# A change to a kernel

A Trainium2 kernel in raw Bass. Each change is traced through the code before it is run; then its result is given, and at the end why.

## The inputs

The reference program's inputs, by name, type and shape:

~~~text
x: float32 [128, 128, 256]
adj: float32 [128, 128]
L0_gnn_w_qkv: float32 [256, 768]
L0_gnn_w_proj: float32 [256, 256]
L0_gnn_b_proj: float32 [256]
L0_gnn_ln_gamma: float32 [256]
L0_gnn_ln_beta: float32 [256]
L1_gnn_Wq: float32 [256, 256]
L1_gnn_Wk: float32 [256, 256]
L1_gnn_Wv: float32 [256, 256]
L2_gnn_W: float32 [256, 256]
L2_gnn_a: float32 [512, 1]
L2_gnn_beta: float32 [1]
L3_gnn_weight: float32 [256, 256]
L3_gnn_bias: float32 [256]
~~~

## The kernel

This version passes the check below. Parts that the changes do not touch are left out, as marked.

~~~python
import numpy as np
import concourse.bass as bass
from concourse import mybir
from contextlib import ExitStack
def gnn_stack(nc, x, adj, adj_t, w_qkv, w_proj, b_proj, gamma, beta_ln, w_q, w_k, w_v_t,
              w_gat, a_gat, beta_gat, w_out, b_out, out):
    f32 = mybir.dt.float32
    f32r = mybir.dt.float32r
    bf16 = mybir.dt.bfloat16
    ALU = mybir.AluOpType
    ACT = mybir.ActivationFunctionType
    AX = mybir.AxisListType
    B, N, D = x.shape
    H = 8
    HD = D // H
    C = D // 128
    PAIRS = B // 2
    RG = 128 // HD
    HC = H // RG
    W33 = HD + 1
    SCALE = float(HD) ** -0.5
    EPS = 1e-5
    MASKED = -1e30
    STREAMS = 6
    x_pairs = x.rearrange("(t b) n d -> t n b d", b=2)
    out_pairs = out.rearrange("(t b) n d -> t n b d", b=2)
    ctx = ExitStack()
    with ctx:
        def sb(name, shape, dt=f32):
            return ctx.enter_context(nc.sbuf_tensor(name, shape, dt))
        def sem(name):
            return ctx.enter_context(nc.semaphore(name))
        def parts(name, shape):
            return [sb(f"{name}_{part}", shape, f32r) for part in ("hi", "lo")]
        adj_sb = sb("adj_sb", [128, N])
        adj_t_sb = sb("adj_t_sb", [128, N])
        w_qkv_sb = sb("w_qkv_sb", [128, C, 3 * D])
# ... lines 38 to 49 left out
        w_qk_p = parts("w_qk", [128, C, D])
        a_gat_bc = sb("a_gat_bc", [128, 2, D])
        b_proj_bc = sb("b_proj_bc", [128, D])
        gamma_bc = sb("gamma_bc", [128, D])
# ... lines 54 to 72 left out
        NORMS = 5
        LN_O = 4
# ... lines 75 to 80 left out
        h_t = [parts(f"h_t{k}", [128, C, 2 * N]) for k in range(3)]
        h_t1_full = sb("h_t1_full", [128, C, 2 * N])
# ... lines 83 to 85 left out
        BC = 2 * HC
# ... lines 87 to 97 left out
        rel = sb("rel", [128, 2, N])
        rel_sq = sb("rel_sq", [128, 2, N])
        sum_sq = sb("sum_sq", [128, 2])
        inv_norm = sb("inv_norm", [128, 2])
        hw = sb("hw", [128, 2, D])
        s_prod = sb("s_prod", [128, 2, 2, D])
        s_sb = sb("s_sb", [128, 2, 2])
        e_sum = sb("e_sum", [128, 2, N])
        e_leaky = sb("e_leaky", [128, 2, N])
        e_mask = sb("e_mask", [128, 2, N])
        e_neg_max = sb("e_neg_max", [128, 2])
        att = sb("att", [128, 2, N])
        att_sum = sb("att_sum", [128, 2])
# ... lines 111 to 117 left out
        mid = ctx.enter_context(nc.psum_tensor("mid", [128, BC, 512], f32))
        bank4 = ctx.enter_context(nc.psum_tensor("bank4", [128, 512], f32))
        bank5 = ctx.enter_context(nc.psum_tensor("bank5", [128, 512], f32))
        bank6 = ctx.enter_context(nc.psum_tensor("bank6", [128, 512], f32))
        bank7 = ctx.enter_context(nc.psum_tensor("bank7", [128, 512], f32))
# ... lines 123 to 135 left out
        h_hi_ready = [sem(f"h_hi_ready{k}") for k in range(3)]
        h_lo_ready = [sem(f"h_lo_ready{k}") for k in range(3)]
        xb_ready, h1_full_ready = sem("xb_ready"), sem("h1_full_ready")
        q_psum, k_psum, v0_psum = sem("q_psum"), sem("k_psum"), sem("v0_psum")
        q_ready, k_ready, v0_ready = sem("q_ready"), [sem(f"k_ready{i}") for i in range(2)], sem("v0_ready")
# ... lines 141 to 145 left out
        o_res_ready, o_gam_ready, x1_ready = sem("o_res_ready"), sem("o_gam_ready"), sem("x1_ready")
        g_psum, g_ready, v1_psum, v1_ready = sem("g_psum"), sem("g_ready"), sem("v1_psum"), sem("v1_ready")
        rel_psum, rel_ready, rel_sq_ready = sem("rel_psum"), sem("rel_ready"), sem("rel_sq_ready")
        sum_sq_psum, sum_sq_ready, inv_norm_ready = sem("sum_sq_psum"), sem("sum_sq_ready"), sem("inv_norm_ready")
        rel_v_psum, x2_ready = sem("rel_v_psum"), sem("x2_ready")
        hw_psum, hw_ready, s_ready = sem("hw_psum"), sem("hw_ready"), sem("s_ready")
        s2_psum, e_sum_ready, e_leaky_ready, e_mask_ready, e_max_ready = (
            sem("s2_psum"), sem("e_sum_ready"), sem("e_leaky_ready"), sem("e_mask_ready"), sem("e_max_ready"))
        att_ready, att_inv_ready, att_norm_ready, att_t_psum, att_t_ready = (
            sem("att_ready"), sem("att_inv_ready"), sem("att_norm_ready"), sem("att_t_psum"), sem("att_t_ready"))
        u_psum, u_exp_ready, x2_exp_ready, x3_ready, x3b_ready = (
            sem("u_psum"), sem("u_exp_ready"), sem("x2_exp_ready"), sem("x3_ready"), sem("x3b_ready"))
        shift3_ready, h3_ready, y_t_psum, y_hi_ready, y_lo_ready, y_psum, x4_ready = (
            sem("shift3_ready"), sem("h3_ready"), sem("y_t_psum"), sem("y_hi_ready"), sem("y_lo_ready"),
            sem("y_psum"), sem("x4_ready"))
        block = ctx.enter_context(nc.Block())
        def done(p, n=1):
            return (p + 1) * n
        def wait_before(eng, s, p, n=1):
            if not isinstance(p, int) or p > 0:
                eng.wait_ge(s, p * n)
        def streams(t):
            return [0 <= t - s < PAIRS for s in range(STREAMS)]
        def run(eng, step):
            for t in range(STREAMS):
                step(t, t % 2, streams(t))
            with eng.Fori(STREAMS, PAIRS - 1, 2) as t:
                step(t, 0, [True] * STREAMS)
                step(t + 1, 1, [True] * STREAMS)
            for t in range(PAIRS, PAIRS + STREAMS - 1):
                step(t, t % 2, streams(t))
        def both(row):
            return row[:].unsqueeze(1).to_broadcast([128, 2, row.shape[-1]])
        CONSTS = [
            (adj_sb, adj),
            (w_q_sb, w_q.rearrange("(c p) n -> p c n", p=128)),
            (w_k_sb, w_k.rearrange("(c p) n -> p c n", p=128)),
            (w_qkv_sb, w_qkv.rearrange("(c p) n -> p c n", p=128)),
            (adj_t_sb, adj_t),
            (w_proj_sb, w_proj.rearrange("(c p) n -> p c n", p=128)),
            (w_v_sb, w_v_t.rearrange("(c p) n -> p c n", p=128)),
# ... lines 187 to 191 left out
            (b_out_bc, b_out.partition_broadcast(128)),
            (a_gat_bc, a_gat.partition_broadcast(128)),
            (beta_gat_bc, beta_gat.partition_broadcast(128)),
        ]
        ALL_CONSTS = 16 * len(CONSTS)
        SPLIT = [(w_qkv_sb, w_qkv_p), (w_proj_sb, w_proj_p), (w_v_sb, w_v_p), (w_gat_sb, w_gat_p),
                 (w_out_sb, w_out_p), (w_qk_sb, w_qk_p)]
        def keys_apart(eng, p, half):
            eng.wait_ge(k_psum, done(p))
            for r in range(half * RG // 2, (half + 1) * RG // 2):
                at = slice(r * HD, (r + 1) * HD)
                dst, src = k_diag[at, :, r, :], bank6[at, :].rearrange("p (h n) -> p h n", h=HC)
                last = eng.tensor_copy(dst, src) if half else eng.activation(dst, src, ACT.Copy)
            last.then_inc(k_ready[half], 1)
        @block.sync
        def _(sp):
            for i in range(2):
                sp.dma_start(x0[:, i], x_pairs[i]).then_inc(x_in[i], 16)
            for dst, src in CONSTS:
                sp.dma_start(dst[:], src).then_inc(const_in, 16)
            def step(t, par, load, store):
                p1, p5 = t - 1, t - 5
                peeled = isinstance(t, int)
                if load:
                    sp.wait_ge(z_ready[0], done(p1))
                    sp.wait_ge(xb_ready, done(p1))
                    sp.dma_start(x0[:, 1 - par], x_pairs[p1 + 2] if peeled else x_pairs[bass.ds(p1 + 2, 1)][0])\
                      .then_inc(x_in[1 - par], 16)
                if store:
                    sp.wait_ge(x4_ready, done(p5))
                    sp.dma_start(out_pairs[p5] if peeled else out_pairs[bass.ds(p5, 1)][0],
                                 x4[:, 1 - par]).then_inc(x_out[1 - par], 16)
            for t in range(STREAMS):
# ... lines 225 to 230 left out
            for i in range(2):
                sp.wait_ge(x_out[i], 16 * (PAIRS // 2))
        @block.tensor
        def _(pe):
            def product(dst, lhs_t, rhs, pick_l, pick_r):
                terms = [(c, a, b) for c in range(C) for a, b in ((0, 0), (0, 1), (1, 0))]
                for n, (c, a, b) in enumerate(terms):
                    last = pe.matmul(dst, pick_l(lhs_t[a], c), pick_r(rhs[b], c),
                                     start=n == 0, stop=n == len(terms) - 1)
                return last
            def transposes(dst, src, k):
                for b in range(2):
                    for c in range(C):
                        last = pe.transpose(dst[:, (c * 2 + b) * N:(c * 2 + b + 1) * N],
                                            src[:, b, c * 128:(c + 1) * 128], ident[:])
                last.then_inc(h_t_psum[k], 1)
            def rows(dst, h, w, w0, signal):
                for b in range(2):
                    last = product(dst[:, b * D:(b + 1) * D], h, w,
                                   lambda a, c: a[:, c, b * N:(b + 1) * N], lambda a, c: a[:, c, w0:w0 + D])
                last.then_inc(signal, 1)
            def columns(dst, w, w0, h, signal):
                for j in range(C):
                    last = product(dst[:, j * 2 * N:(j + 1) * 2 * N], w, h,
                                   lambda a, c: a[:, c, w0 + j * 128:w0 + (j + 1) * 128], lambda a, c: a[:, c])
                last.then_inc(signal, 1)
# ... lines 257 to 266 left out
            def step(t, par, on):
# ... lines 268 to 271 left out
                def transpose_probs(s):
                    pe.wait_ge(probs_ready, done(p2, BC) - (BC - 1 - s))
                    for r in range(RG):
                        last = pe.transpose(mid[:, s, r * N:(r + 1) * N], probs[:, s, r], ident[:])
                    last.then_inc(probs_t_psum, 1)
                def scores(b):
                    for hc in range(HC):
                        s = b * HC + hc
                        pe.matmul(mid[:, s], ident_b[:], mask_b[:].unsqueeze(1).to_broadcast([128, RG, N]),
                                  start=True, stop=False)
                        last = pe.matmul(mid[:, s], q_t[:, par, hc, b * N:(b + 1) * N],
                                         k_diag[:, hc, :, b * N:(b + 1) * N], start=False, stop=True)
                    last.then_inc(scores_psum, 1)
                def heads_times_values(b):
                    pe.wait_ge(probs_t_ready, done(p2, BC) - HC * (1 - b))
                    for h in range(H):
                        last = pe.matmul(mid[:, b, h * W33:(h + 1) * W33], probs_t[:, b * HC + h // RG, h % RG],
                                         v0[:, par, b, h], start=True, stop=True)
                    last.then_inc(heads_psum, 1)
# ... lines 291 to 296 left out
                if front:
                    pe.wait_ge(h_hi_ready[0], done(p1))
                    pe.wait_ge(h_lo_ready[0], done(p1))
                    if on_before[3]:
                        wait_before(pe, x2_ready, p3, 2)
                    elif on_before[1]:
                        wait_before(pe, k_ready[0], p1)
                        wait_before(pe, k_ready[1], p1)
                    columns(bank6, w_qkv_p, 0, h_t[0], q_psum)
                if relation:
# ... lines 307 to 311 left out
                    last.then_inc(o_psum, 1)
                if front:
                    pe.wait_ge(q_ready, done(p1))
                    rows(bank6, h_t[0], w_qkv_p, 2 * D, v0_psum)
                if gat:
                    pe.wait_ge(z_ready[2], done(p4))
                    wait_before(pe, x3_ready, p4)
                    transposes(bank4, z[2], 2)
                if middle:
                    wait_before(pe, o_lo_ready, p2)
                    wait_before(pe, o_ready, p2)
                    scores(1)
                if middle:
                    transpose_probs(0)
                if last_layer:
                    pe.wait_ge(h3_ready, done(p5))
                    if on_before[0]:
                        pe.wait_ge(h_lo_ready[0], done(p1))
                    elif on_before[3]:
                        wait_before(pe, v1_ready, p3)
                    else:
                        wait_before(pe, x4_ready, p5)
                    for c in range(C):
                        for b in range(2):
                            last = pe.matmul(bank7[:, (c * 2 + b) * N:(c * 2 + b + 1) * N],
                                             h3[:, b, c * 128:(c + 1) * 128], adj_t_sb[:], start=True, stop=True)
                    last.then_inc(y_t_psum, 1)
                if middle:
                    transpose_probs(1)
                if gat:
                    pe.wait_ge(h_hi_ready[2], done(p4))
                    pe.wait_ge(h_lo_ready[2], done(p4))
                    rows(bank4, h_t[2], w_gat_p, 0, hw_psum)
                if front:
                    pe.wait_ge(v0_ready, done(p1))
                    columns(bank6, w_qkv_p, D, h_t[0], k_psum)
                if relation:
                    pe.wait_ge(z_ready[1], done(p3))
                    wait_before(pe, sum_sq_ready, p3)
                    transposes(bank5, z[1], 1)
                if last_layer:
                    pe.wait_ge(y_hi_ready, done(p5))
                    pe.wait_ge(y_lo_ready, done(p5))
                    rows(bank7, y_t, w_out_p, 0, y_psum)
                if middle:
                    transpose_probs(2)
                if gat:
                    pe.wait_ge(s_ready, done(p4, 4))
                    pe.wait_ge(hw_ready, done(p4))
                    for b in range(2):
                        last = pe.transpose(bank4[:, 256 + b * N:256 + (b + 1) * N],
                                            s_sb[:, b, 1:2].to_broadcast([128, 128]), ident[:])
                    last.then_inc(s2_psum, 1)
                if middle:
                    transpose_probs(3)
                if relation:
                    pe.wait_ge(h_hi_ready[1], done(p3))
                    pe.wait_ge(h_lo_ready[1], done(p3))
                    columns(bank5, w_qk_p, 0, h_t[1], g_psum)
                if relation:
                    if last_layer:
                        pe.wait_ge(x4_ready, done(p5))
                    elif entry or on_before[0]:
                        pe.wait_ge(h_lo_ready[0], done(p1))
                    rows(bank7, h_t[1], w_v_p, 0, v1_psum)
                if relation:
                    pe.wait_ge(g_ready, done(p3))
                    for b in range(2):
                        for c in range(C):
                            last = pe.matmul(bank5[:, b * N:(b + 1) * N], h_t1_full[:, c, b * N:(b + 1) * N],
                                             g_t[:, c, b * N:(b + 1) * N], start=c == 0, stop=c == C - 1)
                    last.then_inc(rel_psum, 1)
                if middle:
                    heads_times_values(0)
                if gat:
                    pe.wait_ge(att_norm_ready, done(p4, 2))
                    for b in range(2):
                        last = pe.transpose(bank4[:, b * N:(b + 1) * N], att_norm[:, b], ident[:])
                    last.then_inc(att_t_psum, 1)
                if relation:
                    if front:
                        pe.wait_ge(k_ready[0], done(p1))
                        pe.wait_ge(k_ready[1], done(p1))
                    elif on_before[3]:
                        wait_before(pe, x2_ready, p3, 2)
                    pe.wait_ge(v1_ready, done(p3))
                    pe.wait_ge(rel_ready, done(p3))
                    for b in range(2):
                        last = pe.matmul(bank6[:, b * D:(b + 1) * D], rel[:, b], v1[:, b], start=True, stop=True)
                    last.then_inc(rel_v_psum, 1)
                if gat:
                    pe.wait_ge(att_t_ready, done(p4))
                    for b in range(2):
                        last = pe.matmul(bank4[:, b * D:(b + 1) * D], att_t[:, b], hw[:, b], start=True, stop=True)
                    last.then_inc(u_psum, 1)
                if relation:
                    pe.wait_ge(rel_sq_ready, done(p3))
                    for b in range(2):
                        last = pe.matmul(bank5[:, 256 + b:257 + b], rel_sq[:, b], ones[:], start=True, stop=True)
                    last.then_inc(sum_sq_psum, 1)
                if middle:
                    heads_times_values(1)
                if entry:
                    pe.wait_ge(z_ready[0], done(p0))
                    if relation:
                        pe.wait_ge(v1_ready, done(p3))
                    elif on_before[0]:
                        wait_before(pe, h_lo_ready[0], p0)
                    transposes(bank7, z[0], 0)
                if middle:
                    for b in range(2):
                        pe.wait_ge(o_heads_ready, done(p2, 2) - (1 - b))
                        for c in range(C):
                            last = pe.transpose(mid[:, 2, (b * C + c) * N:(b * C + c + 1) * N],
                                                o_heads[:, b, c * 128:(c + 1) * 128], ident[:])
                    last.then_inc(o_t_psum, 1)
            run(pe, step)
        @block.scalar
        def _(act):
            act.wait_ge(const_in, ALL_CONSTS)
            for w, (hi, _) in SPLIT[:-1]:
                act.activation(hi[:], w[:], ACT.Copy).then_inc(w_hi_ready, 1)
            act.wait_ge(folded, 1)
            act.activation(w_qk_sb[:], bank4[:], ACT.Copy).then_inc(folded_ready, 1)
            act.activation(w_qk_p[0][:], bank4[:], ACT.Copy).then_inc(w_hi_ready, 1)
            def step(t, par, on):
                p0, p1, p2, p3, p4, p5 = [t - s for s in range(STREAMS)]
                entry, front, middle, relation, gat, last_layer = on
                def relu_hi(k, p, bank, users):
                    act.wait_ge(h_t_psum[k], done(p))
                    for psum in users:
                        wait_before(act, psum, p)
                    act.activation(h_t[k][0][:], bank[:], ACT.Relu).then_inc(h_hi_ready[k], 1)
                def exps(s):
                    if s % 2 == 0:
                        act.wait_ge(max_ready, done(p2, 2) - (1 - s // 2))
                    wait_before(act, probs_t_psum, p2, BC)
                    for r in range(RG):
                        last = act.activation(probs[:, s, r], mid[:, s, r * N:(r + 1) * N], ACT.Exp,
                                              bias=neg_max[:, s, r:r + 1])
                    last.then_inc(probs_ready, 1)
                def copy_probs_t(s):
                    act.wait_ge(probs_t_psum, done(p2, BC) - (BC - 1 - s))
                    wait_before(act, heads_psum, p2, 2)
                    act.activation(probs_t[:, s], mid[:, s], ACT.Copy).then_inc(probs_t_ready, 1)
                if front:
                    act.wait_ge(q_psum, done(p1))
                    act.activation(q_t[:, 1 - par], bank6[:], ACT.Copy, scale=SCALE).then_inc(q_ready, 1)
                if middle:
                    exps(0)
                if gat:
                    relu_hi(2, p4, bank4, [hw_psum])
                if last_layer:
                    act.wait_ge(shift3_ready, done(p5))
                    wait_before(act, y_t_psum, p5)
                    for b in range(2):
                        last = act.activation(h3[:, b], x3_up[:, 1 - par, b], ACT.Relu, bias=shift3[:, b:b + 1],
                                              scale=rstd[:, 3, b:b + 1])
                    last.then_inc(h3_ready, 1)
                if front:
                    act.wait_ge(v0_psum, done(p1))
                    act.activation(v0[:, 1 - par, :, :, 0:HD], bank6[:].rearrange("p (b h d) -> p b h d", b=2, h=H),
                                   ACT.Copy).then_inc(v0_ready, 1)
                if middle:
                    exps(1)
                if last_layer:
                    act.wait_ge(y_t_psum, done(p5))
                    wait_before(act, y_psum, p5)
                    act.activation(y_t[0][:], bank7[:], ACT.Copy).then_inc(y_hi_ready, 1)
                if middle:
                    copy_probs_t(0)
                if middle:
                    copy_probs_t(1)
                if gat:
                    act.wait_ge(hw_psum, done(p4))
                    act.activation(hw[:], bank4[:], ACT.Copy).then_inc(hw_ready, 1)
                if middle:
                    exps(2)
                if relation:
                    relu_hi(1, p3, bank5, [v1_psum])
                    wait_before(act, rel_psum, p3)
                    act.activation(h_t1_full[:], bank5[:], ACT.Relu).then_inc(h1_full_ready, 1)
                if middle:
                    exps(3)
                if gat:
                    act.wait_ge(s2_psum, done(p4))
                    for b in range(2):
                        act.activation(e_sum[:, b], bank4[:, 256 + b * N:256 + (b + 1) * N], ACT.Identity,
                                       bias=s_sb[:, b, 0:1]).then_inc(e_sum_ready, 1)
                if middle:
                    copy_probs_t(2)
                if middle:
                    copy_probs_t(3)
                if relation:
                    act.wait_ge(g_psum, done(p3))
                    act.activation(g_t[:], bank5[:], ACT.Copy).then_inc(g_ready, 1)
                if front:
                    keys_apart(act, p1, 0)
                if relation:
                    act.wait_ge(v1_psum, done(p3))
                    act.activation(v1[:], bank7[:], ACT.Copy).then_inc(v1_ready, 1)
                if gat:
                    act.wait_ge(e_max_ready, done(p4))
                    wait_before(act, att_norm_ready, p4, 2)
                    for b in range(2):
                        act.activation(att[:, b], e_mask[:, b], ACT.Exp, bias=e_neg_max[:, b:b + 1],
                                       accum_out=att_sum[:, b:b + 1]).then_inc(att_ready, 1)
                if gat:
                    act.wait_ge(att_t_psum, done(p4))
                    act.activation(att_t[:], bank4[:, 0:2 * N], ACT.Copy).then_inc(att_t_ready, 1)
                if gat:
                    act.wait_ge(u_psum, done(p4))
                    wait_before(act, x2_exp_ready, p4)
                    act.activation(u_exp[:].rearrange("p b d -> p (b d)"), bank4[:], ACT.Exp).then_inc(u_exp_ready, 1)
                if entry:
                    relu_hi(0, p0, bank7, [k_psum])
                if middle:
                    act.wait_ge(o_t_psum, done(p2))
                    act.activation(o_t[0][:], mid[:, 2], ACT.Copy).then_inc(o_hi_ready, 1)
            run(act, step)
        @block.vector
        def _(dve):
            dve.wait_ge(const_in, ALL_CONSTS)
            dve.tensor_scalar(mask_b[:], adj_sb[:], 0.0, MASKED, ALU.is_equal, ALU.mult).then_inc(mask_made, 1)
            dve.wait_ge(ident_made, 2)
            dve.tensor_scalar(beta_ident[:], ident[:], beta_gat_bc[:], None, ALU.mult).then_inc(gat_consts_made, 1)
            dve.tensor_scalar(b_out_less[:], b_out_bc[:], -1.0, None, ALU.add).then_inc(gat_consts_made, 1)
            dve.wait_ge(gat_consts_made, 2)
            for n, (w, (hi, lo)) in enumerate(SPLIT):
                dve.wait_ge(w_hi_ready, n + 1)
                if w is w_qk_sb:
                    dve.wait_ge(folded_ready, 1)
                dve.tensor_tensor(lo[:], w[:], hi[:].bitcast(f32), ALU.subtract).then_inc(w_lo_ready, 1)
            def moments(k, p, src):
                wait_before(dve, ln_rstd[k], p)
                for b in range(2):
                    dve.bn_stats(stats[:, k, b], src[:, b]).then_inc(ln_stats[k], 1)
                dve.wait_ge(ln_stats[k], done(p, 2))
                dve.memset(turn[:], 0.0)
                for b in range(2):
                    dve.bn_aggr(mean_var[:, k, b], stats[:, k, b]).then_inc(ln_moments[k], 1)
            def normalize(k, p, dst, src, signal):
                dve.wait_ge(ln_rstd[k], done(p))
                for b in range(2):
                    last = dve.tensor_scalar(dst[:, b], src[:, b], mean_var[:, k, b, 0:1], rstd[:, k, b:b + 1],
                                             ALU.subtract, ALU.mult)
                last.then_inc(signal, 1)
            def relu_lo(k, p, bank):
                dve.wait_ge(h_hi_ready[k], done(p))
                dve.scalar_tensor_tensor(h_t[k][1][:].rearrange("p c n -> p (c n)"), bank[:], 0.0,
                                         h_t[k][0][:].rearrange("p c n -> p (c n)").bitcast(f32),
                                         ALU.max, ALU.subtract).then_inc(h_lo_ready[k], 1)
            def step(t, par, on):
                p0, p1, p2, p3, p4, p5 = [t - s for s in range(STREAMS)]
                entry, front, middle, relation, gat, last_layer = on
                def maxima(half):
                    dve.wait_ge(scores_psum, done(p2, 2) - (1 - half))
                    if half == 0:
                        wait_before(dve, probs_ready, p2, BC)
                    at = slice(2 * half, 2 * half + 2)
                    dve.tensor_reduce(neg_max[:, at], mid[:, at].rearrange("p s (r m) -> p s r m", m=N),
                                      op=ALU.max, axis=AX.X, negate=True).then_inc(max_ready, 1)
                def divide_heads(b):
                    heads = mid[:, b, 0:H * W33].rearrange("p (h d) -> p h d", h=H)
                    dve.wait_ge(heads_psum, done(p2, 2) - (1 - b))
                    dve.reciprocal(inv_sum[:, b], heads[:, :, HD]).then_inc(inv_sum_ready, 1)
                    dve.wait_ge(inv_sum_ready, done(p2, 2) - (1 - b))
                    wait_before(dve, o_t_psum, p2)
                    dve.tensor_tensor(o_heads[:, b].rearrange("p (h d) -> p h d", h=H), heads[:, :, 0:HD],
                                      inv_sum[:, b].unsqueeze(2).to_broadcast([128, H, HD]), ALU.mult)\
                       .then_inc(o_heads_ready, 1)
                if middle:
                    maxima(0)
                if gat:
                    wait_before(dve, h_t_psum[2], p4)
                    normalize(2, p4, z[2], x2[:, par], z_ready[2])
                if relation:
                    dve.wait_ge(o_psum, done(p3))
                    wait_before(dve, o_res_ready, p3)
                    dve.tensor_tensor(o[:], mid[:, 3].rearrange("p (b d) -> p b d", b=2), both(b_proj_bc), ALU.add)\
                       .then_inc(o_ready, 1)
                if last_layer:
                    dve.wait_ge(ln_rstd[3], done(p5))
                    wait_before(dve, h3_ready, p5)
                    dve.scalar_tensor_tensor(shift3[:], mean_var[:, 3, :, 0], -1.0, rstd[:, 3], ALU.mult, ALU.mult)\
                       .then_inc(shift3_ready, 1)
                if relation:
                    dve.wait_ge(o_ready, done(p3))
                    moments(LN_O, p3, o)
                if relation:
                    dve.wait_ge(ln_moments[LN_O], done(p3, 2))
                    for b in range(2):
                        last = dve.scalar_tensor_tensor(o_gam[:, b], o[:, b], mean_var[:, LN_O, b, 0:1], gamma_bc[:],
                                                        ALU.subtract, ALU.mult)
                    last.then_inc(o_gam_ready, 1)
                if gat:
                    relu_lo(2, p4, bank4)
                if relation:
                    dve.wait_ge(o_gam_ready, done(p3))
                    dve.wait_ge(ln_rstd[LN_O], done(p3))
                    dve.wait_ge(o_res_ready, done(p3))
                    for b in range(2):
                        dve.scalar_tensor_tensor(x1[:, 1 - par, b], o_gam[:, b], rstd[:, LN_O, b:b + 1], o_res[:, b],
                                                 ALU.mult, ALU.add).then_inc(x1_ready, 1)
                if relation:
                    dve.wait_ge(x1_ready, done(p3, 2))
                    moments(1, p3, x1[:, 1 - par])
                if middle:
                    maxima(1)
                if relation:
                    wait_before(dve, h_t_psum[1], p3)
                    normalize(1, p3, z[1], x1[:, 1 - par], z_ready[1])
                if last_layer:
                    dve.wait_ge(y_hi_ready, done(p5))
                    dve.tensor_tensor(y_t[1][:].rearrange("p c n -> p (c n)"), bank7[:],
                                      y_t[0][:].rearrange("p c n -> p (c n)").bitcast(f32), ALU.subtract)\
                       .then_inc(y_lo_ready, 1)
                if gat:
                    dve.wait_ge(hw_ready, done(p4))
                    wait_before(dve, s2_psum, p4)
                    for b in range(2):
                        for j in range(2):
                            dve.tensor_tensor_reduce(out=s_prod[:, b, j], in0=hw[:, b], in1=a_gat_bc[:, j],
                                                     scale=1.0, scalar=0.0, op0=ALU.mult, op1=ALU.add,
                                                     accum_out=s_sb[:, b, j:j + 1]).then_inc(s_ready, 1)
                if last_layer:
                    dve.wait_ge(y_psum, done(p5))
                    dve.wait_ge(x3b_ready, done(p5))
                    if not isinstance(t, int) or p5 > 1:
                        dve.wait_ge(x_out[1 - par], 8 * (p5 - (1 - par)))
                    dve.tensor_tensor(x4[:, 1 - par], bank7[:].rearrange("p (b d) -> p b d", b=2), x3b[:], ALU.add)\
                       .then_inc(x4_ready, 1)
                if entry:
                    dve.wait_ge(x_in[par], 8 * (p0 - par + 2))
                    moments(0, p0, x0[:, par])
                if gat:
                    dve.wait_ge(e_sum_ready, done(p4, 2))
                    dve.scalar_tensor_tensor(e_leaky[:], e_sum[:], 0.2, e_sum[:], ALU.mult, ALU.max)\
                       .then_inc(e_leaky_ready, 1)
                if entry:
                    wait_before(dve, h_t_psum[0], p0)
                    normalize(0, p0, z[0], x0[:, par], z_ready[0])
                if gat:
                    dve.wait_ge(e_mask_ready, done(p4))
                    wait_before(dve, att_ready, p4, 2)
                    dve.tensor_reduce(e_neg_max[:], e_mask[:], op=ALU.max, axis=AX.X, negate=True)\
                       .then_inc(e_max_ready, 1)
                if front:
                    keys_apart(dve, p1, 1)
                if gat:
                    dve.wait_ge(att_ready, done(p4, 2))
                    dve.reciprocal(att_inv[:], att_sum[:]).then_inc(att_inv_ready, 1)
                    dve.wait_ge(att_inv_ready, done(p4))
                    wait_before(dve, att_t_psum, p4)
                    for b in range(2):
                        dve.scalar_tensor_tensor(att_norm[:, b], att[:, b], att_inv[:, b:b + 1], beta_ident[:],
                                                 ALU.mult, ALU.add).then_inc(att_norm_ready, 1)
                if relation:
                    dve.wait_ge(rel_psum, done(p3))
                    wait_before(dve, rel_v_psum, p3)
                    dve.tensor_tensor(rel[:], bank5[:, 0:2 * N].rearrange("p (b n) -> p b n", b=2),
                                      both(adj_sb), ALU.mult).then_inc(rel_ready, 1)
                if middle:
                    divide_heads(0)
                if relation:
                    dve.wait_ge(sum_sq_psum, done(p3))
                    dve.tensor_copy(sum_sq[:], bank5[:, 256:258]).then_inc(sum_sq_ready, 1)
                if gat:
                    dve.wait_ge(u_exp_ready, done(p4))
                    dve.scalar_tensor_tensor(x2_exp[:], u_exp[:], 1.0, x2[:, par], ALU.min, ALU.add)\
                       .then_inc(x2_exp_ready, 1)
                    dve.wait_ge(x2_exp_ready, done(p4))
                    dve.scalar_tensor_tensor(x3_up[:, par], bank4[:].rearrange("p (b d) -> p b d", b=2), 0.0, x2_exp[:],
                                             ALU.max, ALU.add).then_inc(x3_ready, 1)
                if middle:
                    divide_heads(1)
                if relation:
                    dve.wait_ge(rel_v_psum, done(p3))
                    dve.wait_ge(inv_norm_ready, done(p3))
                    for b in range(2):
                        dve.scalar_tensor_tensor(x2[:, 1 - par, b], bank6[:, b * D:(b + 1) * D], inv_norm[:, b:b + 1],
                                                 x1[:, 1 - par, b], ALU.mult, ALU.add).then_inc(x2_ready, 1)
                if entry:
                    relu_lo(0, p0, bank7)
                if middle:
                    dve.wait_ge(o_hi_ready, done(p2))
                    wait_before(dve, o_psum, p2)
                    dve.tensor_tensor(o_t[1][:].rearrange("p b c n -> p (b c n)"), mid[:, 2],
                                      o_t[0][:].rearrange("p b c n -> p (b c n)").bitcast(f32), ALU.subtract)\
                       .then_inc(o_lo_ready, 1)
                if gat:
                    dve.wait_ge(x3_ready, done(p4))
                    moments(3, p4, x3_up[:, par])
                if relation:
                    dve.wait_ge(x2_ready, done(p3, 2))
                    moments(2, p3, x2[:, 1 - par])
            run(dve, step)
        @block.gpsimd
        def _(pool):
# ... lines 711 to 724 left out
            def inverse_root(k, p, moments_done):
                pool.wait_ge(ln_moments[k], moments_done)
                pool.tensor_tensor(var_eps[:, k], mean_var[:, k, :, 1], eps[:], ALU.add).then_inc(ln_eps[k], 1)
                pool.wait_ge(ln_eps[k], done(p))
                pool.tensor_tensor(rstd[:, k], var_eps[:, k], minus_half[:], ALU.pow).then_inc(ln_rstd[k], 1)
            def step(t, par, on):
                p0, p1, p2, p3, p4, p5 = [t - s for s in range(STREAMS)]
                entry, front, middle, relation, gat, last_layer = on
                if relation:
                    wait_before(pool, x1_ready, p3, 2)
                    pool.wait_ge(o_ready, done(p3))
                    pool.wait_ge(xb_ready, done(p3))
                    pool.tensor_tensor(o_res[:], o[:], xb[:, 1 - par], ALU.add).then_inc(o_res_ready, 1)
                if relation:
                    inverse_root(LN_O, p3, done(p3, 2))
                if front:
                    pool.wait_ge(x_in[1 - par], 8 * (p1 - (1 - par) + 2))
                    if relation:
                        pool.wait_ge(o_res_ready, done(p3))
                    pool.tensor_tensor(xb[:, 1 - par], x0[:, 1 - par], both(beta_ln_bc), ALU.add).then_inc(xb_ready, 1)
                if relation:
                    wait_before(pool, z_ready[1], p3)
                    inverse_root(1, p3, done(p3, 2))
                if last_layer:
                    pool.wait_ge(x3_ready, done(p5))
                    wait_before(pool, x4_ready, p5)
                    pool.tensor_tensor(x3b[:], x3_up[:, 1 - par], both(b_out_less), ALU.add).then_inc(x3b_ready, 1)
                if relation:
                    pool.wait_ge(h1_full_ready, done(p3))
                    wait_before(pool, v1_psum, p3)
                    pool.tensor_tensor(h_t[1][1][:], h_t1_full[:], h_t[1][0][:].bitcast(f32), ALU.subtract)\
                        .then_inc(h_lo_ready[1], 1)
                if entry:
                    wait_before(pool, z_ready[0], p0)
                    inverse_root(0, p0, done(p0, 2))
                if gat:
                    pool.wait_ge(e_leaky_ready, done(p4))
                    pool.tensor_tensor(e_mask[:], e_leaky[:], both(adj_sb), ALU.mult).then_inc(e_mask_ready, 1)
                if relation:
                    pool.wait_ge(rel_ready, done(p3))
                    wait_before(pool, sum_sq_psum, p3)
                    pool.tensor_tensor(rel_sq[:], rel[:], rel[:], ALU.mult).then_inc(rel_sq_ready, 1)
                    pool.wait_ge(sum_sq_ready, done(p3))
                    wait_before(pool, x2_ready, p3, 2)
                    pool.tensor_tensor(inv_norm[:], sum_sq[:], minus_half[:], ALU.pow).then_inc(inv_norm_ready, 1)
                if gat:
                    wait_before(pool, h3_ready, p4)
                    inverse_root(3, p4, done(p4, 2))
                if relation:
                    wait_before(pool, z_ready[2], p3)
                    inverse_root(2, p3, done(p3, 2))
            run(pool, step)
def kernel(**inputs):
    import concourse.bacc as bacc
    from concourse.bass_utils import run_bass_kernel_spmd
    def laid(a):
        return np.ascontiguousarray(np.asarray(a))
# ... lines 782 to 800 left out
    args = [nc.dram_tensor(f"in_{k}", a.shape, mybir.dt.from_np(a.dtype), kind="ExternalInput").ap()
            for k, a in arrays.items()]
    out = nc.dram_tensor("out_x", arrays["x"].shape, mybir.dt.float32, kind="ExternalOutput").ap()
# ... lines 804 to 810 left out
~~~

## The check

Each version is built for the chip and then run in the instruction-level simulator with its race detector on. The run must end, and the outputs must be finite and agree with the reference within bounds. A version can fail by a data race, a semaphore race, a deadlock, NaN or inf, wrong values, a read of memory that it has not written, or a refusal by the build. The simulator fills memory that was never written with NaN and refuses most reads of bytes that still belong to an earlier tile.

## Change 1, to the kernel above

~~~diff
--- before.py
+++ after.py
@@ -362,12 +362,13 @@
                         last = pe.transpose(bank4[:, 256 + b * N:256 + (b + 1) * N],
                                             s_sb[:, b, 1:2].to_broadcast([128, 128]), ident[:])
                     last.then_inc(s2_psum, 1)
-                if middle:
-                    transpose_probs(3)
                 if relation:
                     pe.wait_ge(h_hi_ready[1], done(p3))
                     pe.wait_ge(h_lo_ready[1], done(p3))
+                    pe.wait_ge(h1_full_ready, done(p3))
                     columns(bank5, w_qk_p, 0, h_t[1], g_psum)
+                if middle:
+                    transpose_probs(3)
                 if relation:
                     if last_layer:
                         pe.wait_ge(x4_ready, done(p5))
@@ -404,13 +405,13 @@
                     for b in range(2):
                         last = pe.matmul(bank4[:, b * D:(b + 1) * D], att_t[:, b], hw[:, b], start=True, stop=True)
                     last.then_inc(u_psum, 1)
+                if middle:
+                    heads_times_values(1)
                 if relation:
                     pe.wait_ge(rel_sq_ready, done(p3))
                     for b in range(2):
                         last = pe.matmul(bank5[:, 256 + b:257 + b], rel_sq[:, b], ones[:], start=True, stop=True)
                     last.then_inc(sum_sq_psum, 1)
-                if middle:
-                    heads_times_values(1)
                 if entry:
                     pe.wait_ge(z_ready[0], done(p0))
                     if relation:
@@ -482,11 +483,11 @@
                     copy_probs_t(0)
                 if middle:
                     copy_probs_t(1)
+                if middle:
+                    exps(2)
                 if gat:
                     act.wait_ge(hw_psum, done(p4))
                     act.activation(hw[:], bank4[:], ACT.Copy).then_inc(hw_ready, 1)
-                if middle:
-                    exps(2)
                 if relation:
                     relu_hi(1, p3, bank5, [v1_psum])
                     wait_before(act, rel_psum, p3)
@@ -634,6 +635,9 @@
                             dve.tensor_tensor_reduce(out=s_prod[:, b, j], in0=hw[:, b], in1=a_gat_bc[:, j],
                                                      scale=1.0, scalar=0.0, op0=ALU.mult, op1=ALU.add,
                                                      accum_out=s_sb[:, b, j:j + 1]).then_inc(s_ready, 1)
+                if relation:
+                    wait_before(dve, v1_psum, p3)
+                    relu_lo(1, p3, bank5)
                 if last_layer:
                     dve.wait_ge(y_psum, done(p5))
                     dve.wait_ge(x3b_ready, done(p5))
@@ -658,6 +662,11 @@
                        .then_inc(e_max_ready, 1)
                 if front:
                     keys_apart(dve, p1, 1)
+                if relation:
+                    dve.wait_ge(rel_psum, done(p3))
+                    wait_before(dve, rel_v_psum, p3)
+                    dve.tensor_tensor(rel[:], bank5[:, 0:2 * N].rearrange("p (b n) -> p b n", b=2),
+                                      both(adj_sb), ALU.mult).then_inc(rel_ready, 1)
                 if gat:
                     dve.wait_ge(att_ready, done(p4, 2))
                     dve.reciprocal(att_inv[:], att_sum[:]).then_inc(att_inv_ready, 1)
@@ -666,16 +675,8 @@
                     for b in range(2):
                         dve.scalar_tensor_tensor(att_norm[:, b], att[:, b], att_inv[:, b:b + 1], beta_ident[:],
                                                  ALU.mult, ALU.add).then_inc(att_norm_ready, 1)
-                if relation:
-                    dve.wait_ge(rel_psum, done(p3))
-                    wait_before(dve, rel_v_psum, p3)
-                    dve.tensor_tensor(rel[:], bank5[:, 0:2 * N].rearrange("p (b n) -> p b n", b=2),
-                                      both(adj_sb), ALU.mult).then_inc(rel_ready, 1)
                 if middle:
                     divide_heads(0)
-                if relation:
-                    dve.wait_ge(sum_sq_psum, done(p3))
-                    dve.tensor_copy(sum_sq[:], bank5[:, 256:258]).then_inc(sum_sq_ready, 1)
                 if gat:
                     dve.wait_ge(u_exp_ready, done(p4))
                     dve.scalar_tensor_tensor(x2_exp[:], u_exp[:], 1.0, x2[:, par], ALU.min, ALU.add)\
@@ -686,13 +687,16 @@
                 if middle:
                     divide_heads(1)
                 if relation:
+                    dve.wait_ge(sum_sq_psum, done(p3))
+                    dve.tensor_copy(sum_sq[:], bank5[:, 256:258]).then_inc(sum_sq_ready, 1)
+                if entry:
+                    relu_lo(0, p0, bank7)
+                if relation:
                     dve.wait_ge(rel_v_psum, done(p3))
                     dve.wait_ge(inv_norm_ready, done(p3))
                     for b in range(2):
                         dve.scalar_tensor_tensor(x2[:, 1 - par, b], bank6[:, b * D:(b + 1) * D], inv_norm[:, b:b + 1],
                                                  x1[:, 1 - par, b], ALU.mult, ALU.add).then_inc(x2_ready, 1)
-                if entry:
-                    relu_lo(0, p0, bank7)
                 if middle:
                     dve.wait_ge(o_hi_ready, done(p2))
                     wait_before(dve, o_psum, p2)
@@ -749,11 +753,6 @@
                     pool.wait_ge(x3_ready, done(p5))
                     wait_before(pool, x4_ready, p5)
                     pool.tensor_tensor(x3b[:], x3_up[:, 1 - par], both(b_out_less), ALU.add).then_inc(x3b_ready, 1)
-                if relation:
-                    pool.wait_ge(h1_full_ready, done(p3))
-                    wait_before(pool, v1_psum, p3)
-                    pool.tensor_tensor(h_t[1][1][:], h_t1_full[:], h_t[1][0][:].bitcast(f32), ALU.subtract)\
-                        .then_inc(h_lo_ready[1], 1)
                 if entry:
                     wait_before(pool, z_ready[0], p0)
                     inverse_root(0, p0, done(p0, 2))
~~~

### Trace

1. The hunks, in order.
   - PE: `columns(bank5, ..., g_psum)` moves ahead of `transpose_probs(3)` and gains a wait on `h1_full_ready`.
   - PE: `heads_times_values(1)` (mid bank 1) moves ahead of the `sum_sq_psum` matmuls (bank5).
   - ACT: `exps(2)` moves ahead of the `hw` copy (bank4).
   - DVE: new `relu_lo(1, p3, bank5)` behind `wait_before(dve, v1_psum, p3)`.
   - DVE: `rel` moves ahead of the `att_inv` group; `sum_sq` moves after `divide_heads(1)`; `relu_lo(0)` moves ahead of the `x2` writes.
   - Pool: the subtract into `h_t[1][1]` goes, with its waits on `h1_full_ready` and `v1_psum`.

2. Can the PE move deadlock? At t=3, p3=0, `columns` needs `h_hi_ready[1]`, `h_lo_ready[1]` and `h1_full_ready` at 1. ACT makes the first and third after `exps(2)` and before `exps(3)`, needing only `h_t_psum[1]`, issued earlier on PE. DVE reaches `relu_lo(1)` after `s_prod`, which at t>=4 needs `hw_ready`, also earlier on ACT. `transpose_probs(3)` then needs `exps(3)`, which does not wait for `g_psum`. ACT's `g` copy follows `copy_probs_t(3)`, and PE issues those transposes before waiting on `g_ready`. No cycle.

3. Does `exps(2)` before `hw` block? It waits for `max_ready` of half 1. `maxima(1)` precedes `s_prod` on DVE and needs only `scores(1)`, issued before `hw_psum`. It closes.

4. Do the DVE moves block? `rel` needs `rel_psum`; PE reaches that before waiting on `att_norm_ready`. `sum_sq` after `divide_heads(1)` needs `heads_psum` at 2(p2+1), and PE now issues that before the `sum_sq_psum` matmuls. These need `rel_sq_ready` from Pool, fed by the earlier `rel`. `relu_lo(0)` needs `h_hi_ready[0]`, whose transposes follow on PE without needing `x2_ready`. Pool gets `sum_sq_ready` before DVE waits on `inv_norm_ready`. The first trips omit blocks on both sides, and at t=8 the Fori bodies have the same order. No cycle.

5. Is reuse of `h_t[1][1]` guarded? At p3=1 DVE waits for `v1_psum >= 1`; the `g` products precede the `v1` products on PE, and MATMULs complete in program order. `h_t1_full` is guarded by ACT's `wait_before(act, rel_psum, p3)`. Its new value reaches the PE read through `pe.wait_ge(h1_full_ready, done(p3))`, which replaces the ordering formerly implied through Pool.

6. Are bank5's later writers ordered? `columns` waits for both ACT reads and, by `h_lo_ready[1]`, for DVE. `rel_psum` waits for `g_ready`; the sum matmul waits for `rel_sq_ready`, which follows `rel_ready`. The next transposes wait for `sum_sq_ready`. Those writes are safe.

7. Are the two readers of bank5 ordered with each other? ACT runs `relu_hi(1, p3, bank5, [v1_psum])`, which increments `h_hi_ready[1]`, then at once
   `act.activation(h_t1_full[:], bank5[:], ACT.Relu).then_inc(h1_full_ready, 1)`.
   DVE `relu_lo` opens with `dve.wait_ge(h_hi_ready[k], done(p))` and reads `bank[:]`. At p3=0 both start from `h_hi_ready[1] = 1`; ACT's `wait_before` on `rel_psum` emits nothing. At p3=5 it wants 5, from the step before. Nothing on DVE waits for `h1_full_ready`, so all 128 partitions and 512 columns of bank5 may be read by both engines together. The Trainium skill's PSUM page says ScalarE-read with VectorE-read in one bank and quadrant raises `PSUM_COLLISION`, reads against reads included. `keys_apart` splits bank6 by partitions 0-63 and 64-127, so it is no counterexample. DVE may reach the wait late, but no semaphore enforces that. The old Pool subtract read only SBUF.

8. The remaining places. The new instruction has one PSUM tensor input, an SBUF second input and an SBUF output, so it is legal for VectorE. `relu_lo(0)` keeps its bank7 guard: ACT's `relu_hi(0)` waited for `k_psum` of the previous pair. The `x2` bank6 reads are still covered by `x2_ready`. Pool's other waits keep their own producers. Some lines of PE `step` are left out, but they cannot add a wait to DVE.

9. Values, counts and progress hold. The one open fault is the unordered pair of bank5 reads, possible from the first relation trip onward. Whether the race detector reports two reads is the remaining uncertainty. The forecast is a PSUM bank conflict between ACT's `h_t1_full` read and DVE's `relu_lo(1)`.

Verdict before the run: it fails with a data race (chance of passing: 39 in 100).

### Result

The version failed with a data race.

~~~text
PsumBankConflict: PSUM bank conflict (core 0): DVE READ(bank5) and the earlier Activation READ(bank5) both use PSUM bank 5, partitions 0-31, and nothing orders them: the earlier instruction is Activation instruction #57 and engine DVE is only synchronized with Activation instructions through #56.
Prior Instruction I-2029 : ACT Activation out=[dt.float32@h_t1_full_set:[[512, 128], [1, 512]]] in=[dt.float32@bank5_set:[[512, 128], [1, 512]], 0, 1, 0] func=ActivationFunctionType.Relu  update:S[h1_full_ready]++1
Current Instruction I-2733 : DVE TensorScalarPtr wait:S[h_hi_ready1]>=1 out=[dt.float32r@h_t1_lo_set:[[512, 128], [1, 512]]] in=[dt.float32@bank5_set:[[512, 128], [1, 512]], 0, dt.float32@h_t1_hi_set:[[512, 128], [1, 512]]] op0=AluOpType.max reverse0=False op1=AluOpType.subtract reverse1=False apply_transpose=False is_tensor_scalar_addr=False is_scalar_tensor_tensor=True is_tensor_tensor_scan=False negate_second_output=False  update:S[h_lo_ready1]++1
~~~

## Trying a fix

Step 7 found this fault. Activation #57 is the `h_t1_full` copy, which increments `h1_full_ready`. DVE's `relu_lo(1)`, waiting only for `h_hi_ready1` at 1, is synchronized through #56. Its `bank5` read must also wait for `h1_full_ready`.

~~~diff
--- before.py
+++ after.py
@@ -638,4 +638,5 @@
                 if relation:
                     wait_before(dve, v1_psum, p3)
+                    dve.wait_ge(h1_full_ready, done(p3))
                     relu_lo(1, p3, bank5)
                 if last_layer:
~~~

The wait puts ACT's second `bank5` read before DVE's read in every relation trip. No increment or buffer is added. ACT reaches that copy needing only the previous `rel_psum`, which DVE's `relu_lo(1)` of this trip does not feed, so no cycle appears. The other moved PSUM readers have ordered partners. The remaining risk is a second conflict hidden by the early stop or lying in left-out lines, and it is small. Chance of passing: 88 in 100.

The patched version passed the check.

The run confirms that this wait clears the conflict and that no other fault stops the check; the version was not run on a chip. It is a cure. It gives up only the colliding overlap and makes PE's own wait on `h1_full_ready` redundant. ACT waiting for `h_lo_ready[1]` before its copy is another place. "needing only the previous `rel_psum`" is false: `relu_hi(1)`, ahead of the copy, waits for this trip's `h_t_psum[1]` and, after the first relation trip, the previous trip's `v1_psum`. Neither needs this trip's `relu_lo(1)`, so there is still no cycle.

## Why change 1 failed

The deciding rule is on the Trainium skill's PSUM page: two engines in one bank and quadrant collide, read against read included. In the passing kernel Pool made the low part from SBUF after `h1_full_ready`, and DVE first read bank5 behind `rel_psum`. That page measured mostly wrong data for overlapping ScalarE and VectorE reads, so a chip is exposed whenever the two overlap. This kernel was not run on one.

The trace in hindsight. The forecast was right. Step 7 decided it and names the exact pair. One step is false. Step 8 says `relu_lo(0)` "keeps its bank7 guard: ACT's `relu_hi(0)` waited for `k_psum`". That wait protects `h_t[0]`, which the key products read; they write bank6. The bank7 reads are ordered by `h_hi_ready[0]`, and the next PE writer of bank7 waits for `h_lo_ready[0]`.

The first result settles the doubt in step 9: the checker does report two reads. That run stopped at the conflict, so it could not test the deadlock conclusions of steps 2 to 4. The patched version keeps the moves and ran to the end, which bears them out.

To carry over. When an elementwise step on a PSUM bank moves to VectorE, list every access of ScalarE and TensorE to that bank in the same 32-partition quadrants, reads included. Check that a semaphore, or a chain of them, orders each one against the new access. A wait on the first of two ScalarE reads does not cover the second.
